# A change to a kernel

A Trainium2 kernel in raw Bass. Each change is traced through the code before it is run; then its result is given, and at the end why.

## The inputs

From the reference program:

~~~python
kernel_name = 'mk_seq_preln_d1_jaxref_r4_f90dc3'
~~~

The reference program's inputs, by name, type and shape:

~~~text
L0_attn_x: float32 [4, 1024, 256]
L0_attn_time_maa_k: float32 [1, 1, 256]
L0_attn_time_maa_v: float32 [1, 1, 256]
L0_attn_time_maa_r: float32 [1, 1, 256]
L0_attn_time_maa_g: float32 [1, 1, 256]
L0_attn_time_decay: float32 [16, 1]
L0_attn_time_faaaa: float32 [16, 1]
L0_attn_Wr: float32 [256, 256]
L0_attn_Wk: float32 [256, 256]
L0_attn_Wv: float32 [256, 256]
L0_attn_Wg: float32 [256, 256]
L0_attn_Wo: float32 [256, 256]
L0_attn_ln_w: float32 [256]
L0_attn_ln_b: float32 [256]
L0_ffn_gate_w: float32 [8, 256]
L0_ffn_w1: float32 [8, 256, 896]
L0_ffn_w2: float32 [8, 896, 256]
L0_ffn_w3: float32 [8, 256, 896]
~~~

## The kernel

This version passes the check below. Parts that the changes do not touch are left out, as marked.

~~~python
from contextlib import ExitStack
import numpy as np
import concourse.bass as bass
from concourse import mybir
F32 = mybir.dt.float32
F32R = mybir.dt.float32r
I32 = mybir.dt.int32
U32 = mybir.dt.uint32
ALU = mybir.AluOpType
ACT = mybir.ActivationFunctionType
AX_X = mybir.AxisListType.X
P = 128
B, T, C = 4, 1024, 256
NTOK = B * T
H = 16
N = C // H
KT = C // P
Q = P
TPS = 2
W = TPS * Q
STEPS = NTOK // W
SPB = T // W
HG = 4
NG = H // HG
GPS = TPS * NG
HPB = H // KT
LN_EPS = 1e-5
GN_EPS = 1e-5 * 64
E = 8
F = 896
FT = F // P
CAP = T * 2 // E * 5 // 4
SLOTS = B * CAP
ST = SLOTS // P
ROW = C + E + 1
# ... lines 36 to 38 left out
class At:
    alone = {}
    def __init__(self, const, reg=None, least=0):
        self.const, self.reg, self.least = const, reg, least
# ... lines 43 to 49 left out
    def wait(self, eng, sem, per=1, more=0):
        v = self.count(per, more)
        if self.reg is None:
            if v > 0:
                eng.wait_ge(sem, v)
        else:
            assert per * (self.least + self.const) + more > 0
            eng.wait_ge(sem, v)
            if eng in At.alone:
                eng.sem_inc(At.alone[eng], 1)
    def valid(self, n):
        return self.reg is not None or 0 <= self.const < n
class Chain:
    def __init__(self, eng, sem):
        self.eng, self.sem, self.n = eng, sem, 0
    def add(self, ins):
        self.n += 1
        ins.then_inc(self.sem, 1)
    def sync(self):
        self.eng.wait_ge(self.sem, self.n)
    def link(self, ins):
        self.add(ins)
        self.sync()
    def reset(self):
        if self.n:
            self.sync()
            self.eng.sem_inc(self.sem, -self.n)
            self.n = 0
def build(nc, x, maa, decay_row, decay_ch, u_row, wrT, wkT, wvT, wgT, woT, lnw, lnb, gateT, w1, w2, w3, out):
    disp = nc.dram_tensor("disp", [E * SLOTS, ROW], F32).ap()
    persist = ExitStack()
    with persist:
        def tensors(ctx):
            def sb(name, shape, dt=F32):
                return ctx.enter_context(nc.sbuf_tensor(name, shape, dt))
            def ps(name, shape):
                return ctx.enter_context(nc.psum_tensor(name, shape, F32))
            return sb, ps
        sems = {}
        def sem(name):
            if name not in sems:
                sems[name] = persist.enter_context(nc.semaphore(name))
            return sems[name]
        At.alone = {nc.sync: sem("sp_waited"), nc.gpsimd: sem("pool_waited")}
        sb, _ = tensors(persist)
# ... lines 95 to 98 left out
        ident = sb("ident", [P, P])
        with ExitStack() as ctx:
            phase_a(nc, *tensors(ctx), ctx, sem, ident, x, maa, decay_row, decay_ch, u_row,
                    (wrT, wkT, wvT, wgT, woT), lnw, lnb, gateT, disp, out)
        with ExitStack() as ctx:
# ... lines 104 to 106 left out
            phase_b(nc, sb2, ps2, ctx, sem, ident, whi, wlo, wraw, w1, w2, w3, disp, out)
def phase_a(nc, sb, ps, ctx, sem, ident, x, maa, decay_row, decay_ch, u_row, weights, lnw, lnb, gateT, disp, out):
    x_sb = sb("x_sb", [P, (STEPS + 1) * TPS, C])
    w_sb = [sb(f"w_sb{k}", [P, KT, C]) for k in range(5)]
    WR, WK, WV, WG, WO = w_sb
    gate_sb = sb("gate_sb", [P, KT, E])
    maa_sb = sb("maa_sb", [P, 4, KT])
    lnw_sb = sb("lnw_sb", [P, KT])
    lnb_sb = sb("lnb_sb", [P, KT])
    lam_row = sb("lam_row", [P, H])
    lam_ch = sb("lam_ch", [P, KT])
    u_sb = sb("u_sb", [P, H])
    vmean = sb("vmean", [P, KT * H])
    dmask = sb("dmask", [P, H, Q])
    kdecay = sb("kdecay", [P, H])
    rdecay = sb("rdecay", [P, KT, Q])
    sdecay = sb("sdecay", [P, KT])
    blockdiag = sb("blockdiag", [P, P])
# ... lines 125 to 130 stand in the diff
    rest_i = sb("rest_i", [P, 1], I32)
    rest = sb("rest", [P, 1])
    iota_i = sb("iota_i", [P, E], I32)
    iota_e = sb("iota_e", [P, E])
# ... lines 135 to 141 stand in the diff
    var1 = sb("var1", [P, TPS])
    rstd1 = sb("rstd1", [P, TPS])
    xn = sb("xn", [P, TPS, C])
    xT = [sb(f"xT{k}", [P, KT, W + 1]) for k in range(2)]
    diff = sb("diff", [P, KT, W])
    mix = [sb(f"mix{k}", [P, KT, W]) for k in range(4)]
    rT = sb("rT", [P, KT, W])
    r_heads = sb("r_heads", [P, KT, HPB, W])
# ... lines 150 to 165 stand in the diff
    st2 = sb("st2", [P, TPS, 6])
    mv2 = sb("mv2", [P, TPS, 2])
    var2 = sb("var2", [P, TPS])
    rstd2 = sb("rstd2", [P, TPS])
    row = [sb(f"row{k}", [P, TPS, ROW]) for k in range(2)]
    x2T = sb("x2T", [P, KT, W])
    lmax = sb("lmax", [P, TPS])
    lsub = sb("lsub", [P, TPS, E])
    lexp = sb("lexp", [P, TPS, E])
# ... lines 175 to 181 left out
    before = [sb(f"before{r}", [P, TPS, E]) for r in range(2)]
    over = sb("over", [P, TPS, E])
    slotf = sb("slotf", [P, TPS, E])
    pick = [sb(f"pick{k}", [P, TPS, E]) for k in range(2)]
    slot_k = sb("slot_k", [P, 2, TPS])
    slot_i = sb("slot_i", [P, 2, TPS], I32)
    mixt = sb("mixt", [P, KT, W])
    pX = ps("pX", [P, KT, W])
    pO = ps("pO", [P, 512])
    pK = ps("pK", [P, 512])
# ... lines 192 to 198 stand in the diff
    p_logit = pK[:, 0:TPS * E].rearrange("p (t e) -> p t e", t=TPS)
    p_count = pK[:, TPS * E:2 * TPS * E].rearrange("p (t e) -> p t e", t=TPS)
# ... lines 201 to 207 stand in the diff
    xt_done, xT_ready = sem("xt_done"), sem("xT_ready")
    diff_ready = sem("diff_ready")
    mix_ready = [sem(f"mix_ready{k}") for k in range(4)]
    proj_done = [sem(f"proj_done{k}") for k in range(4)]
    rT_ready, kT_ready, v_ready, gT_ready = sem("rT_ready"), sem("kT_ready"), sem("v_ready"), sem("gT_ready")
# ... lines 213 to 230 stand in the diff
                step(At(j, s0, SPB))
        for s in range(STEPS, STEPS + 3):
            step(At(s))
# ... lines 234 to 252 stand in the diff
                    post.wait(sp, x1_ready, 1, 1)
                    post.wait(sp, x1_out, 16)
                    q = post.count()
                    dst = out_view[q] if post.reg is None else out_view[bass.ds(q, 1)].rearrange("o p t c -> p (o t) c")
                    sp.dma_start(dst, x1[post.const % 2][:]).then_inc(x1_out, 16)
                if front.valid(STEPS):
                    front.wait(sp, rT_ready, 1, 1)
                    front.wait(sp, att_done, GPS)
                    if front.const == 0 and front.reg is None:
# ... lines 262 to 325 stand in the diff
                    front.wait(pool, intra_done, GPS)
                    front.wait(pool, rT_ready, 1, 1)
                    nc.gpsimd.tensor_tensor(
                        r_dec[:].rearrange("p k (t i) -> p k t i", i=Q), rT[:].rearrange("p k (t i) -> p k t i", i=Q),
                        rdecay[:].unsqueeze(2).to_broadcast([P, KT, TPS, Q]), ALU.mult).then_inc(rdec_ready, 1)
                if att.valid(STEPS):
                    att.wait(pool, wo_done)
                    att.wait(pool, z_ready, 1, 1)
# ... lines 334 to 340 stand in the diff
                                disp, bass.IndirectOffsetOnAxis(ap=slot_i[:, k, t:t + 1], axis=0),
# ... lines 342 to 352 stand in the diff
            for h in range(H):
                nc.scalar.activation(dmask[:, h, :], lag[:], ACT.Exp, scale=lam_row[:, h:h + 1])
            for k in range(KT):
                nc.scalar.activation(rdecay[:, k, :], colf[:], ACT.Exp, scale=lam_ch[:, k:k + 1])
            nc.scalar.activation(kdecay[:], lam_row[:], ACT.Exp, scale=rest[:, 0:1])
            nc.scalar.activation(sdecay[:], lam_ch[:], ACT.Exp, scale=float(Q)).then_inc(set_act, 1)
            def step(s):
                front, att, post = s, s - 1, s - 2
                if front.valid(STEPS):
                    front.wait(act, xt_done, 1, 1)
                    front.wait(act, mix_ready[2])
                    front.wait(act, mix_ready[3])
                    nc.scalar.copy(xT[front.const % 2][:, :, 1:], pX[:]).then_inc(xT_ready, 1)
                if post.valid(STEPS):
                    post.wait(act, x2t_done, 1, 1)
                    post.wait(act, logit_done)
# ... lines 369 to 375 stand in the diff
                    front.wait(act, heads_ready, 16 * HPB)
                    front.wait(act, rdec_ready)
                    nc.scalar.copy(rT[:], pA[:]).then_inc(rT_ready, 1)
                if post.valid(STEPS):
                    post.wait(act, lsub_ready, 1, 1)
                    nc.scalar.activation(lexp[:], lsub[:], ACT.Exp).then_inc(lexp_ready, 1)
                if front.valid(STEPS):
                    front.wait(act, proj_done[1], 1, 1)
                    front.wait(act, att_done, GPS)
# ... lines 385 to 431 stand in the diff
                chain.sync()
            def mixing(s, k):
                s.wait(dve, proj_done[k])
                for c in range(KT):
                    ins = nc.vector.scalar_tensor_tensor(mix[k][:, c, :], diff[:, c, :], maa_sb[:, k, c:c + 1],
                                                         xT[s.const % 2][:, c, 1:], ALU.mult, ALU.add)
                ins.then_inc(mix_ready[k], 1)
            def step(s):
                nxt, front, att, post, send = s + 1, s, s - 1, s - 2, s - 3
                par_f, par_p, par_s = front.const % 2, post.const % 2, send.const % 2
                def mask_scores(g):
                    att.wait(dve, att_done, GPS, g + 1)
                    att.wait(dve, intra_done, GPS, g - 3)
                    q = g % NG
                    nc.vector.tensor_tensor(attm[g % 4][:], pS[g % 2][:], dmask[:, q * HG:(q + 1) * HG, :],
                                            ALU.mult).then_inc(attm_ready, 1)
                def next_state(c):
# ... lines 449 to 456 left out
                    for k in range(KT):
                        ins = nc.vector.scalar_tensor_tensor(new[:, k, :], old[:, k, :], sdecay[:, k:k + 1], kvm[:, k, :],
# ... lines 459 to 463 left out
                if o:
                    post.wait(dve, wo_done, 1, 1)
                    post.wait(dve, x1_out, 16, -16)
                    xs = post.count(TPS)
                    src = x_sb[:, xs:xs + TPS, :] if post.reg is None else x_sb[:, bass.ds(xs, TPS), :]
                    nc.vector.tensor_tensor(x1[par_p][:], src, pO_tok, ALU.add).then_inc(x1_ready, 1)
# ... lines 470 to 490 left out
                if f:
# ... lines 492 to 496 left out
                    front.wait(dve, xT_ready, 1, 1)
                    front.wait(dve, mix_ready[3])
                    chain.sync()
                    nc.vector.tensor_tensor(diff[:], xt[:, :, 0:W], xt[:, :, 1:], ALU.subtract).then_inc(diff_ready, 1)
# ... lines 501 to 515 left out
                if send.valid(STEPS):
                    send.wait(dve, count_done, 1, 1)
# ... lines 518 to 525 left out
                    for k in range(2):
                        chain.add(nc.vector.reduce_sum(slot_k[:, k, :], pick[k][:], axis=AX_X))
                    chain.sync()
                    send.wait(dve, sent, 16 * 2 * TPS)
                    nc.vector.tensor_copy(slot_i[:], slot_k[:]).then_inc(slot_ready, 1)
                if o:
                    post.wait(dve, logit_done, 1, 1)
# ... lines 533 to 541 stand in the diff
                    chain.link(nc.vector.reduce_sum(lsum[:], lexp[:], axis=AX_X))
                    chain.link(nc.vector.reciprocal(lrec[:], lsum[:]))
                    ts = post.count(TPS)
                    src = tok[:, ts:ts + TPS] if post.reg is None else tok[:, bass.ds(ts, TPS)]
                    chain.add(nc.vector.tensor_copy(row[par_p][:, :, ROW - 1].bitcast(I32), src))
                    chain.link(nc.vector.tensor_tensor(prob, lexp[:], lrec[:].unsqueeze(2).to_broadcast([P, TPS, E]), ALU.mult))
# ... lines 548 to 563 left out
                    following = before[1 - par_p][:, 0, :]
                    if post.const % SPB == SPB - 1:
                        chain.add(nc.vector.memset(following, 0.0))
                    else:
                        post.wait(dve, took_ready, 1, 1)
                        chain.add(nc.vector.tensor_tensor(following, before[par_p][:, 1, :], took[par_p][:, 1, :], ALU.add))
# ... lines 570 to 579 stand in the diff
                    chain.sync()
                    for t in range(TPS):
# ... lines 582 to 592 stand in the diff
                    nc.vector.tensor_tensor(k_dec[:].rearrange("p t (h n) -> p t h n", n=N),
                                            pK_tok.rearrange("p t (h n) -> p t h n", n=N),
                                            kdecay[:].unsqueeze(1).unsqueeze(3).to_broadcast([P, TPS, H, N]),
                                            ALU.mult).then_inc(kdec_ready, 1)
                if nxt.valid(STEPS):
                    nxt.wait(dve, rstd1_ready, 1, 1)
                    nxt.wait(dve, stat1_ready, 1, 1)
                    nxt.wait(dve, xt_done)
                    for t in range(TPS):
                        ins = nc.vector.tensor_scalar(xn[:, t, :], xa[:, t, :], mv1[:, t, 0:1], rstd1[:, t:t + 1],
# ... lines 603 to 614 stand in the diff
                    for c in range(KT):
# ... lines 616 to 626 stand in the diff
                            ins = nc.tensor.transpose(pX[:, c, t * Q:(t + 1) * Q], xn[:, t, c * P:(c + 1) * P], ident[:])
                    ins.then_inc(xt_done, 1)
                if post.valid(STEPS):
                    post.wait(pe, zg_ready, 1, 1)
                    post.wait(pe, x2T_ready)
                    for t in range(TPS):
                        for c in range(KT):
                            ins = nc.tensor.matmul(pO_tok[:, t, :], zg[:, c, t * Q:(t + 1) * Q], WO[:, c, :],
                                                   start=(c == 0), stop=(c == KT - 1))
                    ins.then_inc(wo_done, 1)
                if send.valid(STEPS):
                    send.wait(pe, took_ready, 1, 1)
                    if front.valid(STEPS + 1):
                        front.wait(pe, kdec_ready)
                    send.wait(pe, lsub_ready, 1, 1)
                    r = send.const % 2
                    cnt = pK[:, TPS * E:2 * TPS * E]
                    nc.tensor.matmul(cnt, tri[:], took[r][:].rearrange("p t e -> p (t e)"), start=True, stop=False)
                    nc.tensor.matmul(cnt, ones[:], before[r][:].rearrange("p t e -> p (t e)"), start=False, stop=True).then_inc(count_done, 1)
                if att.valid(STEPS):
                    att.wait(pe, kdec_ready, 1, 1)
# ... lines 648 to 654 stand in the diff
                    att.wait(pe, rdec_ready, 1, 1)
                    att.wait(pe, kT_ready, 1, 1)
                    att.wait(pe, heads_ready, 16 * HPB, 16 * HPB)
# ... lines 658 to 664 stand in the diff
                        c, h = divmod(q * HG, HPB)
                        att.wait(pe, attm_ready, GPS, g - 1)
                        nc.tensor.matmul(pS[g % 2][:], kT[:, c, t * Q:(t + 1) * Q], r_heads[:, c, h:h + HG, t * Q:(t + 1) * Q],
                                         start=True, stop=True).then_inc(att_done, 1)
                    def within(g):
# ... lines 670 to 678 stand in the diff
                    for g in range(1, NG + 1):
                        scores(g)
                        within(g - 1)
                if post.valid(STEPS):
                    post.wait(pe, xn2_ready, 1, 1)
                    for t in range(TPS):
                        for c in range(KT):
                            ins = nc.tensor.transpose(pO_ch[:, c, t * Q:(t + 1) * Q], row[post.const % 2][:, t, c * P:(c + 1) * P], ident[:])
                    ins.then_inc(x2t_done, 1)
                if att.valid(STEPS):
# ... lines 689 to 692 left out
                    within(GPS - 1)
                if post.valid(STEPS):
                    post.wait(pe, x2T_ready, 1, 1)
                    if send.valid(STEPS):
                        send.wait(pe, slot_ready, 1, 1)
                    for t in range(TPS):
                        for c in range(KT):
                            ins = nc.tensor.matmul(p_logit[:, t, :], x2T[:, c, t * Q:(t + 1) * Q], gate_sb[:, c, :],
# ... lines 701 to 710 stand in the diff
                        for c in range(KT):
                            ins = nc.tensor.matmul(pA_tok[:, t, :], mix[2][:, c, t * Q:(t + 1) * Q], WV[:, c, :],
                                                   start=(c == 0), stop=(c == KT - 1))
                    ins.then_inc(proj_done[2], 1)
                    front.wait(pe, kT_ready, 1, 1)
                    project(front, 3, pB, WG)
                    if post.valid(STEPS):
                        post.wait(pe, lsub_ready, 1, 1)
                    for t in range(TPS):
# ... lines 720 to 735 stand in the diff
    xtok = sb("xtok", [P, ST, ROW])
    xh = sb("xh", [P, KT, SLOTS], F32R)
    xl = sb("xl", [P, KT, SLOTS], F32R)
    weight = [sb(f"weight{k}", [P, ST]) for k in range(2)]
    index = [sb(f"index{k}", [P, ST], I32) for k in range(2)]
# ... lines 741 to 748 left out
    py = [ps(f"py{k}", [P, 512]) for k in range(2)]
# ... lines 750 to 760 left out
    TB = 2 * NCH - 1
# ... lines 762 to 770 left out
    def walk(step):
        return step
# ... lines 773 to 790 left out
    def bank_of(i, n):
        _, ks, ts = BANKS[i]
        w = len(ts) * P
        src = pt[n % 2][:, 0:len(ks) * w].rearrange("p (k s) -> p k s", k=len(ks))
        cut = (slice(None), slice(ks[0], ks[-1] + 1), slice(ts[0] * P, ts[0] * P + w))
        return src, cut
    def added_before(eng, e, more):
        even, u = pair(e)
        for r in range(NY):
            n = len(range(r, ST * u + more, NY))
            even.wait(eng, added[r], 16 * ST // NY, 16 * n)
    with nc.Block() as block:
        @block.sync
        def _(sp):
            def load_rows(e):
                e.wait(sp, turned, TB)
                e.wait(sp, rows_used, 2)
                sp.dma_start(xtok[:].rearrange("p t c -> p (t c)"), row_of(rows_view, e)).then_inc(rows_in, 16)
            def load_weights(e, m):
                even, u = pair(e)
                k = (3 * u + m) % 2
                e.wait(sp, whi_ready, 3, m - 1)
                e.wait(sp, wlo_ready, 3, m - 1)
                dst = wraw[k][:].rearrange("p (k f) -> p k f", k=KT if m < 2 else FT)
                sp.dma_start(dst, row_of(w_view[m], e)).then_inc(w_in[k], 16)
# ... lines 816 to 818 left out
            def step(e):
                nxt = e + 1
# ... lines 821 to 826 left out
        def _(pool):
            def keep_index(e):
                e.wait(pool, rows_in, 16, 16)
                pool.wait_ge(rows_in, 16)
                nc.gpsimd.tensor_copy(index[e.const % 2][:], xtok[:, :, ROW - 1].bitcast(I32)).then_inc(index_ready, 1)
# ... lines 832 to 834 left out
            def step(e):
                added_before(pool, e, 0)
                even, u = pair(e)
                for t in range(ST):
                    j = ST * u + t
                    e.wait(pool, ysb_ready, ST, t + 1)
# ... lines 841 to 849 left out
        def _(act):
            def split_hi(e, m):
# ... lines 852 to 855 left out
                else:
                    e.wait(act, ffn_done, ST, -ST)
                nc.scalar.copy(whi[e.const % 2][m][:], wraw[(3 * u + m) % 2][:]).then_inc(whi_ready, 1)
            def turn_hi(e, i):
                u = e.const % 2
                src, cut = bank_of(i, TB * u + i)
                e.wait(act, turned, TB, i + 1)
                nc.scalar.copy(xh[cut], src).then_inc(xh_ready, 1)
# ... lines 864 to 869 left out
            def hidden_hi(e, c, f):
# ... lines 871 to 876 left out
                nc.scalar.copy(hh[(u * NCH + c) % 2][:, f, 0:w], hid[k][:, 0:w]).then_inc(hh_ready, 1)
            def scale_out(e, t):
                j = ST * pair(e)[1] + t
                even, u = pair(e)
                e.wait(act, ffn_done, ST, t + 1)
                e.wait(act, weight_ready, 1, 1)
                if e.reg is not None or ST * e.const + t >= NY:
                    even.wait(act, added[j % NY], 16 * ST // NY, 16 * (j // NY))
                nc.scalar.activation(ysb[j % NY][:], py[j % 2][:, 0:C], ACT.Copy, scale=weight[e.const % 2][:, t:t + 1]).then_inc(ysb_ready, 1)
# ... lines 886 to 900 left out
            def step(e):
                nxt = e + 1
# ... lines 903 to 923 left out
            def free_hidden(eng, e, c):
# ... lines 925 to 927 left out
                past.wait(eng, ffn_done, ST, t0 + cnt)
            run(act, step)
        @block.vector
        def _(dve):
            def split_lo(e, m):
# ... lines 933 to 935 left out
                nc.vector.tensor_tensor(wlo[e.const % 2][m][:], wraw[k][:], whi[e.const % 2][m][:].bitcast(F32),
                                        ALU.subtract).then_inc(wlo_ready, 1)
            def turn_lo(e, i):
                src, cut = bank_of(i, TB * (e.const % 2) + i)
                e.wait(dve, xh_ready, TB, i + 1)
                nc.vector.tensor_tensor(xl[cut], src, xh[cut].bitcast(F32), ALU.subtract).then_inc(xl_ready, 1)
            def keep_weight(e):
                e.wait(dve, rows_in, 16, 16)
                e.wait(dve, ysb_ready, ST, -ST)
                col = e.count(1, C)
                src = xtok[:, :, col] if e.reg is None else xtok[:, :, bass.ds(col, 1)].squeeze(2)
                nc.vector.tensor_scalar(weight[e.const % 2][:], src, 1.0, None, ALU.mult).then_inc(weight_ready, 1)
                e.wait(dve, weight_ready, 1, 1)
                dve.sem_inc(rows_used, 1)
            def hidden_value(e, c, f):
# ... lines 951 to 954 left out
                nc.vector.tensor_tensor(hid[k][:, 0:w], gated[k][:, 0:w], p3[k][:, 0:w], ALU.mult).then_inc(hid_ready, 1)
            def hidden_lo(e, c, f):
# ... lines 957 to 961 left out
                nc.vector.tensor_tensor(hl[s][:, f, 0:w], hid[k][:, 0:w], hh[s][:, f, 0:w].bitcast(F32),
                                        ALU.subtract).then_inc(hl_ready, 1)
# ... lines 964 to 975 left out
            def step(e):
                nxt = e + 1
# ... lines 978 to 988 left out
        def _(pe):
            def turn(e, i):
# ... lines 991 to 994 left out
                src, _ = bank_of(i, n)
# ... lines 996 to 1017 left out
            def down(e, t):
# ... lines 1019 to 1024 left out
                e.wait(pe, ysb_ready, ST, t - 1)
# ... lines 1026 to 1040 left out
            def step(e):
                nxt = e + 1
# ... lines 1043 to 1063 left out
    att = "L0_attn_"
# ... lines 1065 to 1083 left out
~~~

## The check

Each version is built for the chip and then run in the instruction-level simulator with its race detector on. The run must end, and the outputs must be finite and agree with the reference within bounds. A version can fail by a data race, a semaphore race, a deadlock, NaN or inf, wrong values, a read of memory that it has not written, or a refusal by the build. The simulator fills memory that was never written with NaN and refuses most reads of bytes that still belong to an earlier tile.

## Change 1, to the kernel above

~~~diff
--- before.py
+++ after.py
@@ -125,6 +125,7 @@
     tri = sb("tri", [P, P])
     ones = sb("ones", [P, P])
     lag_i = sb("lag_i", [P, Q], I32)
+    empty_i = sb("empty_i", [P, ST], I32)
     lag = sb("lag", [P, Q])
     col_i = sb("col_i", [P, Q], I32)
     colf = sb("colf", [P, Q])
@@ -135,7 +136,8 @@
     base_i = sb("base_i", [P, E], I32)
     base = sb("base", [P, E])
     tok = sb("tok", [P, NTOK // P], I32)
-    mhalf = sb("mhalf", [P, TPS * H])
+    mhalf = sb("mhalf", [P, TPS])
+    gn_eps = sb("gn_eps", [P, 1])
     empty = sb("empty", [P, ST, ROW])
     mv1 = sb("mv1", [P, TPS, 2])
     st1 = sb("st1", [P, TPS, 6])
@@ -150,16 +152,13 @@
     r_dec = sb("r_dec", [P, KT, W])
     kT = sb("kT", [P, KT, W])
     k_dec = sb("k_dec", [P, TPS, C])
-    v = sb("v", [P, TPS, C])
+    v_pad = sb("v_pad", [P, TPS, H // 2, 4, N])
     gT = [sb(f"gT{k}", [P, KT, W]) for k in range(2)]
     attm = [sb(f"attm{k}", [P, HG, Q]) for k in range(4)]
     state = [sb(f"state{k}", [P, KT, P]) for k in range(2)]
     kvm = sb("kvm", [P, KT, P])
-    ysq = sb("ysq", [P, TPS, C])
-    ssum = sb("ssum", [P, TPS * H])
-    gvar = sb("gvar", [P, TPS * H])
-    grstd = sb("grstd", [P, TPS * H])
-    yn = sb("yn", [P, TPS, C])
+    ysq = sb("ysq", [P, KT, W])
+    yn = sb("yn", [P, KT, W])
     z = sb("z", [P, KT, W])
     zg = sb("zg", [P, KT, W])
     x1 = [sb(f"x1_{k}", [P, TPS, C]) for k in range(2)]
@@ -192,7 +191,7 @@
     pA = ps("pA", [P, KT, W])
     pB = ps("pB", [P, KT, W])
     pS = [ps(f"pS{k}", [P, HG, Q]) for k in range(2)]
-    pY = ps("pY", [P, TPS, C])
+    pY = ps("pY", [P, KT, W])
     pO_tok = pO[:, :].rearrange("p (t c) -> p t c", t=TPS)
     pO_ch = pO[:, :].rearrange("p (k w) -> p k w", k=KT)
     pK_tok = pK[:, :].rearrange("p (t c) -> p t c", t=TPS)
@@ -201,7 +200,7 @@
     pA_tok = pA[:, :, :].rearrange("p a b -> p (a b)").rearrange("p (t c) -> p t c", t=TPS)
     p_kv = pA[:, :, :].rearrange("p a b -> p (a b)").rearrange("p (t k c) -> p t k c", t=TPS, k=KT)
     x_in = sem("x_in")
-    const_in = sem("const_in")
+    const_in, decay_in = sem("const_in"), sem("decay_in")
     set_dve, set_pool, set_act = sem("set_dve"), sem("set_pool"), sem("set_act")
     empty_out = sem("empty_out")
     stat1_ready, rstd1_ready, xn_ready = sem("stat1_ready"), sem("rstd1_ready"), sem("xn_ready")
@@ -213,18 +212,20 @@
     heads_ready, rdec_ready = sem("heads_ready"), sem("rdec_ready")
     kt_done, kdec_ready, kv_done, state_ready = sem("kt_done"), sem("kdec_ready"), sem("kv_done"), sem("state_ready")
     att_done, attm_ready, intra_done = sem("att_done"), sem("attm_ready"), sem("intra_done")
-    ysq_ready, ssum_ready, grstd_ready, yn_ready = sem("ysq_ready"), sem("ssum_ready"), sem("grstd_ready"), sem("yn_ready")
-    zt_done, z_ready, zg_ready, wo_done = sem("zt_done"), sem("z_ready"), sem("zg_ready"), sem("wo_done")
+    ysq_ready, ssum_done, gstd_ready, yn_ready = sem("ysq_ready"), sem("ssum_done"), sem("gstd_ready"), sem("yn_ready")
+    z_ready, zg_ready, wo_done = sem("z_ready"), sem("zg_ready"), sem("wo_done")
     x1_ready, x1_out, stat2_ready, rstd2_ready = sem("x1_ready"), sem("x1_out"), sem("stat2_ready"), sem("rstd2_ready")
     xn2_ready, x2t_done, x2T_ready = sem("xn2_ready"), sem("x2t_done"), sem("x2T_ready")
     logit_done, lsub_ready, lexp_ready, took_ready = sem("logit_done"), sem("lsub_ready"), sem("lexp_ready"), sem("took_ready")
     count_done, slot_ready, sent = sem("count_done"), sem("slot_ready"), sem("sent")
     dve_chain, pool_chain = sem("dve_chain"), sem("pool_chain")
-    NCONST = 5 + 7
+    NCONST = 5 + 5
     x_view = x.rearrange("(b t p) c -> b p t c", b=B, p=P)
     out_view = out[0:NTOK, :].rearrange("(s t p) c -> s p t c", t=TPS, p=P)
-    def walk(eng, step):
+    def walk(eng, step, before={}):
         for s in range(-1, SPB):
+            if s in before:
+                before[s]()
             step(At(s))
         with eng.Fori(SPB, STEPS - SPB + 1, SPB) as s0:
             for j in range(SPB):
@@ -234,19 +235,22 @@
     with nc.Block() as block:
         @block.sync
         def _(sp):
-            sp.dma_start(x_sb[:, 0:T // P, :], x_view[0]).then_inc(x_in, 16)
+            sp.dma_start(x_sb[:, 0:TPS, :], x_view[0][:, 0:TPS, :]).then_inc(x_in, 16)
+            sp.dma_start(maa_sb[:], maa).then_inc(const_in, 16)
             for k in range(5):
                 sp.dma_start(w_sb[k][:], weights[k].rearrange("(k p) c -> p k c", p=P)).then_inc(const_in, 16)
-            for dst, src in ((gate_sb, gateT.rearrange("(k p) e -> p k e", p=P)), (maa_sb, maa),
-                             (lnw_sb, lnw), (lnb_sb, lnb), (lam_row, decay_row), (lam_ch, decay_ch), (u_sb, u_row)):
+            for dst, src in ((gate_sb, gateT.rearrange("(k p) e -> p k e", p=P)), (lnw_sb, lnw), (lnb_sb, lnb), (u_sb, u_row)):
                 sp.dma_start(dst[:], src).then_inc(const_in, 16)
+            sp.wait_ge(x_in, 16)
+            sp.dma_start(x_sb[:, TPS:T // P, :], x_view[0][:, TPS:, :]).then_inc(x_in, 16)
             for b in range(1, B):
-                sp.wait_ge(x_in, 16 * b)
+                sp.wait_ge(x_in, 16 * (b + 1))
                 sp.dma_start(x_sb[:, b * T // P:(b + 1) * T // P, :], x_view[b]).then_inc(x_in, 16)
-            sp.wait_ge(set_pool, 1)
-            for e in range(E):
-                sp.dma_start(disp[e * SLOTS:(e + 1) * SLOTS, :].rearrange("(p t) c -> p (t c)", p=P),
-                             empty[:, :, :].rearrange("p t c -> p (t c)")).then_inc(empty_out, 16)
+            def clear_table():
+                sp.wait_ge(set_pool, 3)
+                for e in range(E):
+                    sp.dma_start(disp[e * SLOTS:(e + 1) * SLOTS, :].rearrange("(p t) c -> p (t c)", p=P),
+                                 empty[:, :, :].rearrange("p t c -> p (t c)")).then_inc(empty_out, 16)
             def step(s):
                 front, post = s, s - 2
                 if post.valid(STEPS):
@@ -262,64 +266,62 @@
                         sp.wait_ge(set_dve, 1)
                     for h in range(HPB):
                         sp.dma_start(r_heads[h * N:(h + 1) * N, :, h, :], rT[h * N:(h + 1) * N, :, :]).then_inc(heads_ready, 16)
-            walk(sp, step)
+            walk(sp, step, {1: clear_table})
             sp.wait_ge(x1_out, 16 * STEPS)
         @block.gpsimd
         def _(pool):
             chain = Chain(pool, pool_chain)
-            nc.gpsimd.memset(empty[:], 0.0)
-            chain.link(nc.gpsimd.iota(lag_i[:, 0:ST], pattern=[[1, ST]], base=NTOK, channel_multiplier=ST))
-            nc.gpsimd.tensor_copy(empty[:, :, ROW - 1].bitcast(I32), lag_i[:, 0:ST]).then_inc(set_pool, 1)
             chain.add(nc.gpsimd.memset(ones[:], 1.0))
             chain.add(nc.gpsimd.memset(mhalf[:], -0.5))
-            chain.add(nc.gpsimd.memset(blockdiag[:], 1.0))
-            chain.link(nc.gpsimd.memset(x_sb[:, STEPS * TPS:, :], 0.0))
-            pool.wait_ge(set_pool, 1)
-            chain.add(nc.gpsimd.affine_select(out=ident[:], in_=ones[:], compare_op=ALU.is_equal, fill=0.0,
-                                              base=0, pattern=[[1, P]], channel_multiplier=-1))
-            chain.add(nc.gpsimd.affine_select(out=tri[:], in_=ones[:], compare_op=ALU.is_ge, fill=0.0,
-                                              base=0, pattern=[[1, P]], channel_multiplier=-1))
-            bd = blockdiag[:].rearrange("p (g n) -> p g n", n=N)
-            chain.link(nc.gpsimd.affine_select(out=bd, in_=bd, compare_op=ALU.is_ge, fill=0.0,
-                                               base=0, pattern=[[-N, P // N], [0, N]], channel_multiplier=1))
-            chain.link(nc.gpsimd.affine_select(out=bd, in_=bd, compare_op=ALU.is_ge, fill=0.0,
-                                               base=N - 1, pattern=[[N, P // N], [0, N]], channel_multiplier=-1))
             chain.add(nc.gpsimd.iota(lag_i[:], pattern=[[1, Q]], base=-1, channel_multiplier=-1))
             chain.add(nc.gpsimd.iota(col_i[:], pattern=[[1, Q]], base=0, channel_multiplier=0))
-            chain.add(nc.gpsimd.iota(rest_i[:], pattern=[[0, 1]], base=Q - 1, channel_multiplier=-1))
-            chain.add(nc.gpsimd.iota(iota_i[:], pattern=[[1, E]], base=0, channel_multiplier=0))
-            chain.add(nc.gpsimd.iota(base_i[:], pattern=[[SLOTS, E]], base=-1, channel_multiplier=0))
-            chain.link(nc.gpsimd.iota(tok[:], pattern=[[P, NTOK // P]], base=0, channel_multiplier=1))
-            chain.reset()
-            nc.gpsimd.engine_nop().then_inc(set_pool, 1)
-            pool.wait_ge(set_act, 2)
-            nc.gpsimd.affine_select(out=dmask[:], in_=dmask[:], compare_op=ALU.is_gt, fill=0.0,
-                                    base=0, pattern=[[0, H], [1, Q]], channel_multiplier=-1).then_inc(set_pool, 1)
-            pool.wait_ge(empty_out, 16 * E)
+            chain.link(nc.gpsimd.iota(rest_i[:], pattern=[[0, 1]], base=Q - 1, channel_multiplier=-1))
+            nc.gpsimd.affine_select(out=ident[:], in_=ones[:], compare_op=ALU.is_equal, fill=0.0,
+                                    base=0, pattern=[[1, P]], channel_multiplier=-1).then_inc(set_pool, 1)
+            def tables():
+                chain.add(nc.gpsimd.memset(blockdiag[:], 1.0))
+                chain.add(nc.gpsimd.memset(gn_eps[:], GN_EPS))
+                chain.add(nc.gpsimd.iota(iota_i[:], pattern=[[1, E]], base=0, channel_multiplier=0))
+                chain.add(nc.gpsimd.iota(base_i[:], pattern=[[SLOTS, E]], base=-1, channel_multiplier=0))
+                chain.add(nc.gpsimd.iota(empty_i[:], pattern=[[1, ST]], base=NTOK, channel_multiplier=ST))
+                chain.add(nc.gpsimd.iota(tok[:], pattern=[[P, NTOK // P]], base=0, channel_multiplier=1))
+                chain.add(nc.gpsimd.affine_select(out=tri[:], in_=ones[:], compare_op=ALU.is_ge, fill=0.0,
+                                                  base=0, pattern=[[1, P]], channel_multiplier=-1))
+                chain.sync()
+                bd = blockdiag[:].rearrange("p (g n) -> p g n", n=N)
+                chain.link(nc.gpsimd.affine_select(out=bd, in_=bd, compare_op=ALU.is_ge, fill=0.0,
+                                                   base=0, pattern=[[-N, P // N], [0, N]], channel_multiplier=1))
+                chain.link(nc.gpsimd.affine_select(out=bd, in_=bd, compare_op=ALU.is_ge, fill=0.0,
+                                                   base=N - 1, pattern=[[N, P // N], [0, N]], channel_multiplier=-1))
+                chain.reset()
+                pool.wait_ge(set_act, 2)
+                nc.gpsimd.affine_select(out=dmask[:], in_=dmask[:], compare_op=ALU.is_gt, fill=0.0,
+                                        base=0, pattern=[[0, H], [1, Q]], channel_multiplier=-1).then_inc(set_pool, 1)
+            def empty_rows():
+                chain.link(nc.gpsimd.memset(empty[:], 0.0))
+                chain.add(nc.gpsimd.tensor_copy(empty[:, :, ROW - 1].bitcast(I32), empty_i[:]))
+                chain.link(nc.gpsimd.memset(x_sb[:, STEPS * TPS:, :], 0.0))
+                chain.reset()
+                nc.gpsimd.engine_nop().then_inc(set_pool, 1)
             def step(s):
                 nxt, front, att, post, send = s + 1, s, s - 1, s - 2, s - 3
                 if post.valid(STEPS):
                     post.wait(pool, stat2_ready, 1, 1)
-                    pool.wait_ge(set_pool, 3)
+                    pool.wait_ge(set_pool, 1)
                     chain.link(nc.gpsimd.tensor_scalar(var2[:], mv2[:, :, 1], LN_EPS, None, ALU.add))
                     nc.gpsimd.tensor_tensor(rstd2[:], var2[:], mhalf[:, 0:TPS], ALU.pow).then_inc(rstd2_ready, 1)
                 if front.valid(STEPS):
                     g = 3
                     front.wait(pool, diff_ready, 1, 1)
                     front.wait(pool, proj_done[g])
-                    pool.wait_ge(set_pool, 3)
+                    pool.wait_ge(set_pool, 1)
                     for k in range(KT):
                         chain.add(nc.gpsimd.tensor_scalar(mixt[:, k, :], diff[:, k, :], maa_sb[:, g, k:k + 1], None, ALU.mult))
                     chain.sync()
                     nc.gpsimd.tensor_tensor(mix[g][:], mixt[:], xT[front.const % 2][:, :, 1:], ALU.add).then_inc(mix_ready[g], 1)
-                if att.valid(STEPS):
-                    att.wait(pool, ssum_ready, 1, 1)
-                    pool.wait_ge(set_pool, 3)
-                    chain.link(nc.gpsimd.tensor_scalar(gvar[:], ssum[:], 1.0 / N, GN_EPS, ALU.mult, ALU.add))
-                    nc.gpsimd.tensor_tensor(grstd[:], gvar[:], mhalf[:], ALU.pow).then_inc(grstd_ready, 1)
                 if nxt.valid(STEPS):
                     nxt.wait(pool, stat1_ready, 1, 1)
-                    pool.wait_ge(set_pool, 3)
+                    pool.wait_ge(set_pool, 1)
                     chain.link(nc.gpsimd.tensor_scalar(var1[:], mv1[:, :, 1], LN_EPS, None, ALU.add))
                     nc.gpsimd.tensor_tensor(rstd1[:], var1[:], mhalf[:, 0:TPS], ALU.pow).then_inc(rstd1_ready, 1)
                 if front.valid(STEPS):
@@ -334,7 +336,9 @@
                     nc.gpsimd.tensor_tensor(zg[:], z[:], gT[att.const % 2][:], ALU.mult).then_inc(zg_ready, 1)
                 if send.valid(STEPS):
                     send.wait(pool, slot_ready, 1, 1)
-                    pool.wait_ge(set_pool, 3)
+                    if send.reg is None and send.const == 0:
+                        pool.wait_ge(empty_out, 16 * E)
+                    pool.wait_ge(set_pool, 1)
                     for k in range(2):
                         for t in range(TPS):
                             nc.gpsimd.indirect_dma_start(
@@ -342,11 +346,13 @@
                                 row[send.const % 2][:, t, :], None,
                                 bounds_check=E * SLOTS - 1, oob_is_err=False).then_inc(sent, 16)
                 chain.reset()
-            walk(pool, step)
+            walk(pool, step, {0: tables, 1: empty_rows})
             pool.wait_ge(sent, 16 * 2 * TPS * STEPS)
         @block.scalar
         def _(act):
-            act.wait_ge(const_in, 16 * NCONST)
+            for dst, src in ((lam_row, decay_row), (lam_ch, decay_ch)):
+                nc.scalar.dma_start(dst[:], src).then_inc(decay_in, 16)
+            act.wait_ge(decay_in, 32)
             nc.scalar.activation(lam_row[:], lam_row[:], ACT.Exp)
             nc.scalar.activation(lam_ch[:], lam_ch[:], ACT.Exp).then_inc(set_act, 1)
             act.wait_ge(set_dve, 2)
@@ -369,7 +375,7 @@
                     nc.scalar.copy(x2T[:], pO_ch).then_inc(x2T_ready, 1)
                 if att.valid(STEPS):
                     att.wait(act, intra_done, GPS, GPS)
-                    att.wait(act, yn_ready)
+                    att.wait(act, ssum_done)
                     nc.scalar.activation(ysq[:], pY[:], ACT.Square).then_inc(ysq_ready, 1)
                 if front.valid(STEPS):
                     front.wait(act, proj_done[0], 1, 1)
@@ -385,47 +391,60 @@
                     nc.scalar.copy(kT[:], pB[:]).then_inc(kT_ready, 1)
                     front.wait(act, proj_done[2], 1, 1)
                     front.wait(act, intra_done, GPS)
-                    nc.scalar.copy(v[:], pA_tok).then_inc(v_ready, 1)
+                    nc.scalar.copy(v_pad[:, :, :, 0:4:3, :].rearrange("p t m a n -> p (t m) a n"),
+                                   pA_tok.rearrange("p t (m a n) -> p (t m) a n", a=2, n=N)).then_inc(v_ready, 1)
+                if att.valid(STEPS):
+                    att.wait(act, ssum_done, 1, 1)
+                    act.wait_ge(set_pool, 2)
+                    att.wait(act, z_ready)
+                    nc.scalar.activation(yn[:], pX[:], ACT.Sqrt, scale=1.0 / N, bias=gn_eps[:, 0:1]).then_inc(gstd_ready, 1)
+                if front.valid(STEPS):
                     front.wait(act, proj_done[3], 1, 1)
                     front.wait(act, zg_ready, 1, -1)
                     nc.scalar.activation(gT[front.const % 2][:], pB[:], ACT.Gelu).then_inc(gT_ready, 1)
                 if att.valid(STEPS):
-                    att.wait(act, zt_done, 1, 1)
+                    att.wait(act, yn_ready, 1, 1)
                     att.wait(act, zg_ready)
                     for k in range(KT):
-                        ins = nc.scalar.activation(z[:, k, :], pX[:, k, :], ACT.Identity,
+                        ins = nc.scalar.activation(z[:, k, :], yn[:, k, :], ACT.Identity,
                                                    scale=lnw_sb[:, k:k + 1], bias=lnb_sb[:, k:k + 1])
                     ins.then_inc(z_ready, 1)
             walk(act, step)
         @block.vector
         def _(dve):
             chain = Chain(dve, dve_chain)
-            nc.vector.memset(r_heads[:], 0.0).then_inc(set_dve, 1)
-            dve.wait_ge(set_pool, 2)
+            dve.wait_ge(set_pool, 1)
             chain.link(nc.vector.tensor_copy(lag[:], lag_i[:]))
             chain.add(nc.vector.tensor_scalar(lag[:], lag[:], 0.0, None, ALU.max))
             chain.add(nc.vector.tensor_copy(colf[:], col_i[:]))
             chain.add(nc.vector.tensor_copy(rest[:], rest_i[:]))
-            chain.add(nc.vector.tensor_copy(iota_e[:], iota_i[:]))
-            chain.add(nc.vector.tensor_copy(base[:], base_i[:]))
-            chain.add(nc.vector.memset(state[0][:], 0.0))
-            chain.add(nc.vector.memset(before[0][:], 0.0))
-            dve.wait_ge(const_in, 16 * NCONST)
-            wv4 = WV[:].rearrange("p k (h n) -> p (k h) n", n=N)
-            chain.link(nc.vector.reduce_sum(vmean[:], wv4, axis=AX_X))
-            chain.link(nc.vector.tensor_scalar(vmean[:], vmean[:], 1.0 / N, None, ALU.mult))
-            chain.add(nc.vector.tensor_tensor(wv4, wv4, vmean[:].unsqueeze(2).to_broadcast([P, KT * H, N]), ALU.subtract))
+            nc.vector.memset(r_heads[:], 0.0).then_inc(set_dve, 1)
             dve.wait_ge(set_act, 1)
             chain.add(nc.vector.tensor_scalar(lam_ch[:], lam_ch[:], 1.0e30, -1.0, ALU.min, ALU.mult))
             chain.sync()
             nc.vector.tensor_scalar(lam_row[:], lam_row[:], 1.0e30, -1.0, ALU.min, ALU.mult).then_inc(set_dve, 1)
-            dve.wait_ge(set_pool, 3)
-            for h in range(H):
-                ins = nc.vector.scalar_tensor_tensor(dmask[:, h, :], ident[:], u_sb[:, h:h + 1], dmask[:, h, :],
-                                                     ALU.mult, ALU.add)
-            ins.then_inc(set_dve, 1)
-            dve.wait_ge(set_dve, 3)
+            chain.add(nc.vector.memset(v_pad[:], 0.0))
+            chain.add(nc.vector.memset(state[0][:], 0.0))
+            chain.add(nc.vector.memset(before[0][:], 0.0))
             chain.reset()
+            def center_v():
+                dve.wait_ge(const_in, 16 * NCONST)
+                dve.wait_ge(set_act, 2)
+                wv4 = WV[:].rearrange("p k (h n) -> p (k h) n", n=N)
+                chain.link(nc.vector.reduce_sum(vmean[:], wv4, axis=AX_X))
+                chain.link(nc.vector.tensor_scalar(vmean[:], vmean[:], 1.0 / N, None, ALU.mult))
+                nc.vector.tensor_tensor(wv4, wv4, vmean[:].unsqueeze(2).to_broadcast([P, KT * H, N]), ALU.subtract).then_inc(set_dve, 1)
+                chain.reset()
+            def bonus():
+                dve.wait_ge(set_pool, 2)
+                chain.add(nc.vector.tensor_copy(iota_e[:], iota_i[:]))
+                chain.add(nc.vector.tensor_copy(base[:], base_i[:]))
+                for h in range(H):
+                    ins = nc.vector.scalar_tensor_tensor(dmask[:, h, :], ident[:], u_sb[:, h:h + 1], dmask[:, h, :],
+                                                         ALU.mult, ALU.add)
+                ins.then_inc(set_dve, 1)
+                dve.wait_ge(set_dve, 4)
+                chain.reset()
             def ln_stats(src, stats, mv):
                 for t in range(TPS):
                     chain.add(nc.vector.bn_stats(stats[:, t, :], src[:, t, :]))
@@ -533,9 +552,6 @@
                     chain.link(nc.vector.reduce_max(lmax[:], p_logit, axis=AX_X))
                     nc.vector.tensor_tensor(lsub[:], p_logit, lmax[:].unsqueeze(2).to_broadcast([P, TPS, E]),
                                             ALU.subtract).then_inc(lsub_ready, 1)
-                if a:
-                    att.wait(dve, ysq_ready, 1, 1)
-                    nc.vector.reduce_sum(ssum[:], ysq[:].rearrange("p t (h n) -> p (t h) n", n=N), axis=AX_X).then_inc(ssum_ready, 1)
                 if o:
                     post.wait(dve, lexp_ready, 1, 1)
                     prob = row[par_p][:, :, C:C + E]
@@ -570,10 +586,10 @@
                 if nxt.valid(STEPS):
                     if nxt.reg is None:
                         nxt_b = nxt.const // SPB
-                        dve.wait_ge(x_in, 16 * min(B, nxt_b + 1))
+                        dve.wait_ge(x_in, 16 * (nxt_b + 2 if nxt.const else 1))
                         xa = x_sb[:, nxt.const * TPS:(nxt.const + 1) * TPS, :]
                     else:
-                        dve.wait_ge(x_in, 16 * B)
+                        dve.wait_ge(x_in, 16 * (B + 1))
                         xa = x_sb[:, bass.ds(nxt.count(TPS), TPS), :]
                     for t in range(TPS):
                         chain.add(nc.vector.bn_stats(st1[:, t, :], xa[:, t, :]))
@@ -582,11 +598,9 @@
                         ins = nc.vector.bn_aggr(mv1[:, t, :], st1[:, t, :])
                     ins.then_inc(stat1_ready, 1)
                 if a:
-                    att.wait(dve, grstd_ready, 1, 1)
-                    att.wait(dve, zt_done)
-                    nc.vector.tensor_tensor(yn[:].rearrange("p t (h n) -> p (t h) n", n=N),
-                                            pY[:].rearrange("p t (h n) -> p (t h) n", n=N),
-                                            grstd[:].unsqueeze(2).to_broadcast([P, TPS * H, N]), ALU.mult).then_inc(yn_ready, 1)
+                    att.wait(dve, gstd_ready, 1, 1)
+                    chain.link(nc.vector.reciprocal(yn[:], yn[:]))
+                    nc.vector.tensor_tensor(yn[:], pY[:], yn[:], ALU.mult).then_inc(yn_ready, 1)
                 if f:
                     front.wait(dve, kt_done, 1, 1)
                     front.wait(dve, kv_done)
@@ -603,12 +617,10 @@
                                                       ALU.subtract, ALU.mult)
                     ins.then_inc(xn_ready, 1)
                 chain.reset()
-            walk(dve, step)
+            walk(dve, step, {0: center_v, 1: bonus, 2: lambda: dve.wait_ge(set_pool, 3)})
         @block.tensor
         def _(pe):
-            pe.wait_ge(const_in, 16 * NCONST)
-            pe.wait_ge(set_pool, 2)
-            pe.wait_ge(set_dve, 3)
+            pe.wait_ge(set_pool, 1)
             def project(s, k, dst, w):
                 s.wait(pe, mix_ready[k], 1, 1)
                 for m in range(KT):
@@ -616,11 +628,23 @@
                         ins = nc.tensor.matmul(dst[:, m, :], w[:, c, m * P:(m + 1) * P], mix[k][:, c, :],
                                                start=(c == 0), stop=(c == KT - 1))
                 ins.then_inc(proj_done[k], 1)
+            def v_block(t, c):
+                return v_pad[:, t, c * HPB // 2:(c + 1) * HPB // 2, 0:4:3, :]
+            def group_norm(att, front):
+                att.wait(pe, ysq_ready, 1, 1)
+                if front.valid(STEPS):
+                    front.wait(pe, xT_ready, 1, 1)
+                att.wait(pe, gstd_ready)
+                for k in range(KT):
+                    ins = nc.tensor.matmul(pX[:, k, :], blockdiag[:], ysq[:, k, :], start=True, stop=True)
+                ins.then_inc(ssum_done, 1)
             def step(s):
                 front, att, post, send = s, s - 1, s - 2, s - 3
+                if s.reg is None and s.const == 1:
+                    pe.wait_ge(set_pool, 2)
                 if front.valid(STEPS):
                     front.wait(pe, xn_ready, 1, 1)
-                    front.wait(pe, z_ready, 1, -1)
+                    front.wait(pe, gstd_ready, 1, -1)
                     front.wait(pe, xT_ready)
                     for t in range(TPS):
                         for c in range(KT):
@@ -648,7 +672,7 @@
                     att.wait(pe, v_ready, 1, 1)
                     for t in range(TPS):
                         for c in range(KT):
-                            ins = nc.tensor.matmul(p_kv[:, t, c, :], k_dec[:, t, c * P:(c + 1) * P], v[:, t, c * P:(c + 1) * P],
+                            ins = nc.tensor.matmul(p_kv[:, t, c, :], k_dec[:, t, c * P:(c + 1) * P], v_block(t, c),
                                                    start=True, stop=True)
                     ins.then_inc(kv_done, 1)
                     att.wait(pe, yn_ready)
@@ -658,7 +682,7 @@
                     def across(t):
                         att.wait(pe, state_ready, TPS, t)
                         for c in range(KT):
-                            nc.tensor.matmul(pY[:, t, c * P:(c + 1) * P], r_dec[:, c, t * Q:(t + 1) * Q], state[t][:, c, :],
+                            nc.tensor.matmul(pY[:, c, t * Q:(t + 1) * Q], state[t][:, c, :], r_dec[:, c, t * Q:(t + 1) * Q],
                                              start=(t == 0 and c == 0), stop=False, skip_group_check=True)
                     def scores(g):
                         t, q = divmod(g, NG)
@@ -670,9 +694,10 @@
                         t, q = divmod(g, NG)
                         att.wait(pe, attm_ready, GPS, g + 1)
                         for h in range(HG):
-                            col = (q * HG + h) * N
-                            ins = nc.tensor.matmul(pY[:, t, col:col + N], attm[g % 4][:, h, :], v[:, t, col:col + N],
-                                                   start=False, stop=(g == GPS - 1 and h == HG - 1), skip_group_check=True)
+                            c, pos = divmod(q * HG + h, HPB)
+                            ins = nc.tensor.matmul(pY[pos // 2 * 2 * N:(pos // 2 + 1) * 2 * N, c, t * Q:(t + 1) * Q],
+                                                   v_pad[:, t, (q * HG + h) // 2, pos % 2 * 2:(pos % 2 + 1) * 2, :].rearrange("p a n -> p (a n)"),
+                                                   attm[g % 4][:, h, :], start=False, stop=(g == GPS - 1 and h == HG - 1), skip_group_check=True)
                         ins.then_inc(intra_done, 1)
                     across(0)
                     scores(0)
@@ -701,10 +726,16 @@
                                                    start=(c == 0), stop=(c == KT - 1))
                     ins.then_inc(logit_done, 1)
                 if front.valid(STEPS):
+                    if front.reg is None and front.const == 0:
+                        pe.wait_ge(const_in, 16 * NCONST)
+                        pe.wait_ge(set_dve, 3)
                     front.wait(pe, state_ready, TPS)
                     project(front, 0, pA, WR)
                     front.wait(pe, gT_ready)
                     project(front, 1, pB, WK)
+                if att.valid(STEPS):
+                    group_norm(att, front)
+                if front.valid(STEPS):
                     front.wait(pe, mix_ready[2], 1, 1)
                     front.wait(pe, rT_ready, 1, 1)
                     for t in range(TPS):
@@ -720,16 +751,6 @@
                         for c in range(KT):
                             ins = nc.tensor.transpose(pK_tok[:, t, c * P:(c + 1) * P], kT[:, c, t * Q:(t + 1) * Q], ident[:])
                     ins.then_inc(kt_done, 1)
-                if att.valid(STEPS):
-                    att.wait(pe, yn_ready, 1, 1)
-                    if front.valid(STEPS):
-                        front.wait(pe, xT_ready, 1, 1)
-                    else:
-                        att.wait(pe, z_ready)
-                    for t in range(TPS):
-                        for c in range(KT):
-                            ins = nc.tensor.transpose(pX[:, c, t * Q:(t + 1) * Q], yn[:, t, c * P:(c + 1) * P], ident[:])
-                    ins.then_inc(zt_done, 1)
             walk(pe, step)
 def phase_b(nc, sb, ps, ctx, sem, ident, whi, wlo, wraw, w1, w2, w3, disp, out):
     CW = max(n for _, n in CHUNKS) * P
~~~

### Trace

1. The hunks in order.
 - Tiles: `empty_i` and `gn_eps` are added, `mhalf` shrinks, `v` becomes `v_pad` [P,2,8,4,16], `ysq` and `yn` become channel-major, and `ssum`, `gvar`, `grstd` go.
 - PSUM: `pY` becomes [P,KT,W], still 2 KiB per partition.
 - Semaphores: `decay_in`, `ssum_done`, `gstd_ready` come in; `zt_done`, `ssum_ready`, `grstd_ready` go; NCONST is 10.
 - `walk` takes callbacks run before given static steps.
 - Sync: x batch 0 is split in two loads; `clear_table` moves to step 1.
 - Pool: setup is split into a prelude, `tables` (0) and `empty_rows` (1).
 - Scalar: own decay loads, Square, `v_pad` copy, Sqrt, z from `yn`.
 - Vector: `center_v` (0), `bonus` (1), a wait (2), reciprocal and multiply.
 - Tensor: `group_norm`, transposed `across` and `within`, late waits.

2. Counts. `const_in` gets maa, five weights, gate, lnw, lnb and u: 10 × 16 = 160 = 16·NCONST. `x_in`: the first part gives 16, the rest 32, b=1..3 give 48, 64, 80, each issued after a wait for the former total. Vector waits 16 for nxt=0, 32 for nxt=1..3 and 48 for nxt=4 (3 static steps plus step 3). The loop, s=4..15, waits 80 = 16·(B+1). The counts match the bytes read.

3. `set_pool` is 1 after `ident`, 2 after the `dmask` select, 3 after `empty_rows`. Does every reader hold the right value? Value 1 covers `ones`, `mhalf`, `lag_i`, `col_i`, `rest_i`, since `chain.link` on `rest_i` waits for all five. Value 2 covers `blockdiag`, `gn_eps`, `iota_i`, `base_i`, `tok`, `tri` through `chain.reset()`. Scalar waits 2 before `gn_eps`; tensor waits 2 at step 1, its first `blockdiag` use; vector waits 2 in `bonus`. The zero row of `x_sb`, read at nxt=16, is covered by vector's wait for 3 before step 2. Pool alone makes these increments, and all waits are `wait_ge` on a rising count.

4. `set_dve`: `r_heads` 1, `lam_row` 2, `WV` 3, `dmask` bonus 4. Scalar waits 2 after its Exp; vector waits `set_act` 1 first, which scalar reaches on `decay_in` 32 alone. No cycle. `tables` waits `set_act` 2, which needs only `set_dve` 2. `center_v` also waits `set_act` 2, so vector may read `kdecay` and `sdecay`; pool may read `rdecay` at step 0 for the same reason.

5. Scalar lost its `const_in` wait. Who orders `lnw_sb` and `lnb_sb`? The z activation follows `proj_done[0]`, which tensor posts after `pe.wait_ge(const_in, 16 * NCONST)`. Pool's `maa_sb` read follows `diff_ready` from vector, after `center_v`. Both are closed.

6. `state[0]` and `v_pad` zeros: `across(0)` for att=0 waits on a count of 0. The memsets precede `chain.reset()`, then `center_v` raises `set_dve` to 3, and tensor waits 3 at front=0, before its step 1. Scalar's `v_pad` write follows `proj_done[2]`, after the same wait.

7. Cleared table: `clear_table` waits `set_pool` 3, reached after pool's step 0. That step needs `diff_ready`, `stat1_ready` and `rT_ready` of step 0. None needs sync's step 1. The first scatter, at send=0 (s=3, static), waits `empty_out` 128 = 16·E. It is ordered.

8. `across`: stationary `state[t][:, c, :]` [k, v], moving `r_dec` [k, token], so the output is [v channel, token], which fits `pY[:, c, tQ]`. `within`: stationary 32 columns, moving `attm` [key, query], output 32 partitions at 0, 32, 64 or 96. Head 0 takes slots 0:2 = (v, 0); head 1 takes 2:4 = (0, v). The scalar copy fills slots 0 and 3, in head order. For head 13: c=1, pos=5, partitions 64:96, pair 6, slots 2:4, v in the upper 16. Correct.

9. Could the accumulate bits break with 32-partition writes? The Trainium skill (PSUM) says a first matmul clears the whole bank on the quadrants it writes, and bits are set per quadrant and column. `across(0)` with c=0 writes 128 partitions and clears all four quadrants; later writes cover whole quadrants. `pY` is 2·256·4 = 2048 B, one bank. Column tiles may share a bank, and K is 128 throughout, so there are no differing row tiles.

10. `v_block` is [P,4,2,16], strides 64, 48, 1: 128 moving columns against `p_kv[:, t, c, :]` [P,128]. Element order is head order. Is the differing rank accepted? The printed lines do not settle this, and the Trainium skill does not say. Counts agree; a residual build risk stays.

11. `pX` hand-offs. Step s: transposes wait `gstd_ready` ≥ s−1, the Sqrt of att s−2. `group_norm` waits `xT_ready` s+1, so the copy is out. At s=16 front is invalid, and `att.wait(pe, gstd_ready)` gives 15, the prior Sqrt. `ysq` is rewritten after `ssum_done` ≥ att. `yn` is rewritten by Sqrt after `z_ready` ≥ att. `pY` is rewritten after `yn_ready` ≥ att, which follows Square and the vector read; those two reads are ordered through `gstd_ready`.

12. Order cycles in a middle step. Tensor: attention, logits, proj 0, 1, `group_norm`, v, proj 3, kt. Scalar: Square, rT, lexp, kT, v, Sqrt, gT, z. Square precedes what `group_norm` needs; v needs proj 2, which follows `group_norm`; Sqrt needs only `ssum_done`. Vector's `yn` comes after its `diff` and the `lsub` that scalar's lexp needs. The mix calls on vector lie in omitted lines, between `diff` and the slot code by numbering, before `yn`. Pool no longer waits for group statistics, and `zg` follows `z_ready`. No loop appears.

13. Arithmetic: `WV` is centred per head, so head means of y are zero. Blockdiag times the squares gives each channel its head's sum; Sqrt(sum/16 + GN_EPS), reciprocal, times `pY` equals the old pow form. `lnw` and `lnb` are per channel. Vector takes one PSUM input, `pY`. The in-place reciprocal is followed by a `chain.link`.

14. Space: `v_pad` adds 6144 B, others remove about 460 B, net near 5.7 KB per partition. The phase-A printed tiles come to about 157 KB; the persistent tiles are in omitted lines, so the total cannot be formed.

15. Weighing: every moved read has an ordering wait, and the counts fit. The riskiest new access is `within` writing 32-partition slices of `pY` beside `across`; the clear over all four quadrants by `across(0)` closes it. The remaining doubts are the `v_block` operand and unseen space, both build matters. The forecast is that it passes.

Verdict before the run: it passes the check (chance of passing: 77 in 100).

### Result

The version passed the check.

## Why change 1 passed

A near version failed with a data race:

~~~text
RaceCondition: Single-core race (core 0)
READ(blockdiag) without proper synchronization with prior op WRITE(blockdiag) which is Pool instruction #14, but this READ is only synchronized with Pool instructions through #12.
Prior Instruction I-267 :  PL Memset out=[dt.float32@blockdiag_set:[[128, 128], [1, 128]]] mode=Const constant=1065353216  update:S[pool_chain]++1
Current Instruction I-274 :  PL TensorScalarAffineSelect out=[dt.float32@blockdiag_set:[[128, 128], [1, 128]]] in=[R[Pool_zero], dt.float32@blockdiag_set:[[128, 128], [1, 128]]] base=0 pattern=[[-16, 8], [0, 16]] channel_multiplier=1 compare_op=AluOpType.is_ge fill_value=nan  update:S[pool_chain]++1
~~~

From that version to this one:

~~~diff
--- before.py
+++ after.py
@@ -288,4 +288,5 @@
                 chain.add(nc.gpsimd.affine_select(out=tri[:], in_=ones[:], compare_op=ALU.is_ge, fill=0.0,
                                                   base=0, pattern=[[1, P]], channel_multiplier=-1))
+                chain.sync()
                 bd = blockdiag[:].rearrange("p (g n) -> p g n", n=N)
                 chain.link(nc.gpsimd.affine_select(out=bd, in_=bd, compare_op=ALU.is_ge, fill=0.0,
@@ -299,5 +300,5 @@
             def empty_rows():
                 chain.link(nc.gpsimd.memset(empty[:], 0.0))
-                chain.link(nc.gpsimd.tensor_copy(empty[:, :, ROW - 1].bitcast(I32), empty_i[:]))
+                chain.add(nc.gpsimd.tensor_copy(empty[:, :, ROW - 1].bitcast(I32), empty_i[:]))
                 chain.link(nc.gpsimd.memset(x_sb[:, STEPS * TPS:, :], 0.0))
                 chain.reset()
~~~

The place most easily broken is the new `tables()` on Pool. `chain.add(nc.gpsimd.memset(blockdiag[:], 1.0))` writes the tile, and the first `affine_select` on `bd` reads it back on the same engine. `add` only increments `pool_chain`; only `sync` waits.

In the near version the last wait before that select was in the `chain.reset()` that ends `step(At(-1))`, which `walk` runs before `tables`. It waits for 6, five prelude increments and the `var1` link, and then takes the count back to 0. The memset follows it. This fits the message: the write is "Pool instruction #14", while the read is ordered "through #12". The message names the pair, `I-267` and `I-274`.

The added `chain.sync()` waits for 7, counted from that reset: the seven increments in `tables()` (`blockdiag`, `gn_eps`, `iota_i`, `base_i`, `empty_i`, `tok`, `tri`). The two linked selects then order each other, and `chain.reset()` precedes `set_pool` 2, which tensor awaits before its first use of `blockdiag`.

In the kernel before the change, the `chain.link` on the `x_sb` memset followed the `blockdiag` memset and gave this wait.

The deciding rule comes from the message: issue order on Pool does not order a read after a write; a wait or an explicit drain covering the write must. The near version on a chip: not run.

The trace in hindsight. The forecast was right, but no step tested the `blockdiag` memset against the select that reads it inside Pool. For `blockdiag`, step 3 checked only readers after `set_pool` 2.

Step 14 is false. "`v_pad` adds 6144 B": it takes 2·8·4·16·4 = 4096 B and replaces `v` of 2048 B, so it adds 2048 B. "net near 5.7 KB": with 460 B removed elsewhere, the net is 1588 B. "about 157 KB": the printed phase-A SBUF tiles sum to 150,988 B.

Step 12 rested partly on left-out vector lines for the place of the mix calls. The result settles the doubts of steps 10 and 14: the build took the `v_block` operand and found the space.

To carry over. When setup on Pool is regrouped into `chain.add` runs, check for each instruction that reads a tile written in the same run that a `sync` or `link` counting that write stands between them.
